# Two-layer graph convolution with residual LayerNorm, then shared and routed experts

A Trainium2 kernel in raw Bass, and a series of changes to it. Each change is traced through the code, then its result is given.

The kernel records one instruction list per engine; `do` adds a semaphore increment and returns a token, and `wait` turns tokens into semaphore waits. SP loads the weights through four raw buffers, and each unit is split into a high part by the scalar engine and a low part by the vector engine or Pool. For the graph layers, one-hot rows of 85 edge chunks pass through a ring of 15 slots, and the tensor engine accumulates them into an edge-count matrix in PSUM, skipping tiles a group does not touch by branching on loaded registers. The counts are transposed and multiplied with the transformed tokens, and the dictionary `free` keeps the last readers of each of the eight PSUM banks for the next writer to wait on. The expert part runs blocks of 128 tokens, those after the first under branches on each expert's token count, with `Skips` adding the semaphore increments of skipped blocks.

## The inputs

The reference program's inputs, by name, type and shape:

~~~text
x: float32 [625, 1024]
src: int32 [10625]
dst: int32 [10625]
L0_gnn_W_self0: float32 [1024, 1024]
L0_gnn_W_neigh0: float32 [1024, 1024]
L0_gnn_b0: float32 [1024]
L0_gnn_W_self1: float32 [1024, 1024]
L0_gnn_W_neigh1: float32 [1024, 1024]
L0_gnn_b1: float32 [1024]
L0_ffn_gate_w: float32 [8, 1024]
L0_ffn_experts_gate_up: float32 [8, 2816, 1024]
L0_ffn_experts_down: float32 [8, 1024, 1408]
L0_ffn_shared_gate_w: float32 [176, 1024]
L0_ffn_shared_up_w: float32 [176, 1024]
L0_ffn_shared_down_w: float32 [1024, 176]
L0_ffn_shared_expert_gate_w: float32 [1, 1024]
~~~

## The kernel

This version passes the check below. Parts that the changes do not touch are left out, as marked.

~~~python
import numpy as np
import concourse.bass as bass
from concourse import mybir
from contextlib import ExitStack, contextmanager
F32 = mybir.dt.float32
F32R = mybir.dt.float32r
F16 = mybir.dt.float16
I32 = mybir.dt.int32
ALU = mybir.AluOpType
ACT = mybir.ActivationFunctionType
AX = mybir.AxisListType
N = 625
TP = 125
NT = 5
D = 1024
KC = 8
NE = 8
NEDGE = 10625
EC = NEDGE // TP
GE = 5
NG = EC // GE
RING = 15
HW = 314
IC = 11
NB = 5
YROWS = 2 * N + NB * 128
UNIT = 2048
NRAW = 4
NHL = 2
SW = 362
EPS = 1e-5
class Counter:
    def __init__(self, sem, step=1):
        self.sem, self.step, self.n = sem, step, 0
    def now(self):
        return (self.sem, self.n)
class Engine:
    def __init__(self, sem, kind):
        self.main = Counter(sem)
        self.kind = kind
        self.ops = []
        self.top = self.ops
        self.seen = {}
        self.regs = None
    def wait(self, *tokens):
        for sem, n in tokens:
            if n > self.seen.get(id(sem), 0):
                self.seen[id(sem)] = n
                self.ops.append(lambda e, s=sem, v=n: e.wait_ge(s, v))
    def run(self, fn):
        self.ops.append(fn)
    def do(self, fn, counter=None):
        c = counter or self.main
        c.n += c.step
        self.ops.append(lambda e, s=c.sem, k=c.step: fn(e).then_inc(s, k))
        return (c.sem, c.n)
    def then(self, fn):
        self.wait(self.do(fn))
    @contextmanager
    def branch(self, cond):
        outer, seen = self.ops, dict(self.seen)
        self.ops = []
        yield
        outer.append((cond, self.ops))
        self.ops, self.seen = outer, seen
    @contextmanager
    def when(self, x, b):
        if b == 0:
            yield
        else:
            with self.branch(lambda: self.regs[x] > 128 * b):
                yield
    def replay(self, e):
        def go(ops):
            for op in ops:
                if isinstance(op, tuple):
                    cond, body = op
                    with e.If(cond()):
                        go(body)
                else:
                    op(e)
        go(self.top)
def build(nc, x, src, dst, b0, b1, wn0, ws0, wn1, ws1, sgu, sd, wgu, wd, out):
    ctx = ExitStack()
    with ctx:
        def sem(name):
            return ctx.enter_context(nc.semaphore(name))
        def sb(name, shape, dt):
            return ctx.enter_context(nc.sbuf_tensor(name, shape, dt))
# ... lines 90 to 93 left out
        zero16 = sb("zero16", [128, 128], F16)
        ones = sb("ones", [128, 128], F32)
        before = sb("before", [128, NE, NE], F32)
        stm = sb("stm", [128, NE, NE], F32)
        start = sb("start", [128, NE], F32)
        starti = sb("starti", [128, NE], I32)
        tokid = sb("tokid", [128, NT], F16)
        b0t = sb("b0t", [128, KC], F32)
        thr = sb("thr", [128, 4], F32)
        first = sb("lowest", [128, NG], F32)
        last = sb("highest", [128, NG], F32)
        ends = sb("ends", [128, 2], F32)
        over = sb("over", [128, 2, 4], F32)
        tiles = sb("tiles", [128, 2], F32)
        win = sb("win", [1, 2 * NG], I32)
        nsrcf = sb("nsrcf", [128, EC], F32)
        deg = sb("deg", [128, NT], F32)
        dinv = sb("dinv", [128, NT], F32)
        dinvT = sb("dinvT", [128, NT], F32)
        degmax = sb("degmax", [128, 1], F32)
        degtop = sb("degtop", [1, 1], I32)
        srcf = sb("srcf", [128, EC], F32)
        dstf = sb("dstf", [128, EC], F32)
        st = sb("st", [128, NT, 2, 6], F32)
        mv = sb("mv", [128, NT, 2], F32)
# ... lines 119 to 153 left out
        def at(name, shape, dt, offset):
            return nc.alloc_sbuf_tensor_at(name, shape, dt, offset=base + offset)
# ... lines 156 to 162 left out
        zh = at("zh", [128, KC, NT, 128], F32R, R2)
        zl = at("zl", [128, KC, NT, 128], F32R, R2 + 20480)
        yTh = at("yTh", [128, KC, 640], F32R, R2)
        yTl = at("yTl", [128, KC, 640], F32R, R2 + 20480)
        x2Th = at("x2Th", [128, KC, 640], F32R, R2)
        x2Tl = at("x2Tl", [128, KC, 640], F32R, R2 + 20480)
        ath = at("ath", [128, NT, 640], F32R, RA)
        atl = at("atl", [128, NT, 640], F32R, RA + 12800)
        an = at("an", [128, NT, 640], F32, XR)
        srci = at("srci", [128, EC], I32, XR + 16384)
        dsti = at("dsti", [128, EC], I32, XR + 16736)
        xres = at("xres", [128, NT, D], F32, XR)
        onehot = [at("ohA", [128, 10, 2, 640], F16, RA), at("ohB", [128, 4, 2, 640], F16, XR + 4096),
                  at("ohC", [128, 1, 2, 640], F16, RX)]
        away = [at("away0", [128, 640], F16, XR + 14336), at("away1", [128, 640], F16, RX + 2560)]
        ohs = [t[:, i, 0, :] for t, n in zip(onehot, (10, 4, 1)) for i in range(n)]
        ohd = [t[:, i, 1, :] for t, n in zip(onehot, (10, 4, 1)) for i in range(n)]
        r32 = [at(f"r32{i}", [128, 640], F32, RX + 2560 * i) for i in range(2)]
        b1t = at("b1t", [128, D], F32, RX)
        dinvB = at("dinvB", [128, 640], F32, RX + 5120)
        diag = at("diag", [128, NT, 128], F32, XR + 12800)
        x2 = [at(f"x2{i}", [128, D], F32, RX + 4096 * i) for i in range(2)]
        hsTh = at("hsTh", [128, 2, 640], F32R, RA)
        hsTl = at("hsTl", [128, 2, 640], F32R, RA + 5120)
        hs = at("hs", [128, NT, 176], F32, RA + 10240)
        sg = at("sg", [128, NT, 176], F32, R1 + 24576)
        Pm = at("Pm", [128, NT, 640], F16, R1 + 16384)
        gt = at("gt", [128, NT, NE, NE], F32, R1 + 36864)
        eq = at("eq", [128, NT, NE, NE], F32, R1 + 38144)
# ... lines 192 to 207 left out
        yhi = [at("yhi0", [128, NT, 512], F32, 97280), at("yhi1", [128, NT, 512], F32, R2)]
        at("end", [128, 8], F32, RX + 9216)
        ps = ctx.enter_context(nc.psum_tensor("ps", [128, 4096], F32))
        def bank(k):
            return ps[:, 512 * k:512 * k + 512]
        x2d = nc.dram_tensor("x2d", [N, D], F32, kind="Internal").ap()
        yd = nc.dram_tensor("yd", [YROWS, D], F32, kind="Internal").ap()
        yd_half = yd.rearrange("r (h c) -> (r h) c", h=2)
        accd = nc.dram_tensor("accd", [N, D], F32, kind="Internal").ap()
        pe, act, dve, pool, sp = (Engine(sem(f"s_{n}"), k) for n, k in (
            ("pe", mybir.EngineType.PE), ("act", mybir.EngineType.Activation), ("dve", mybir.EngineType.DVE),
            ("pool", mybir.EngineType.Pool), ("sp", mybir.EngineType.SP)))
        def registers(eng, into, ap, top=None):
            eng.run(lambda e: into.extend(nc.values_load_multi_w_load_instructions(
                ap, engines=[eng.kind], min_val=0 if top else None, max_val=top, bass_reorder=False)[1]))
        def dma_counter(name):
            return Counter(sem(name), 16)
        xt_ = "j p h -> p j h"
        x_t = x.rearrange("(j p) h -> p j h", p=TP)
        x2_t = x2d.rearrange("(j p) h -> p j h", p=TP)
        acc_t = accd.rearrange("(j p) h -> p j h", p=TP)
        out_t = out.rearrange("(j p) h -> p j h", p=TP)
        units = []
        for w in (wn0, ws0, wn1, ws1):
            for q in range(4):
                units.append((w[q // 2, q % 2] if len(w.shape) == 4 else w[q], 128, UNIT))
        units += [(sgu[0], 128, 4 * SW), (sgu[1], 128, 4 * SW), (sd, 128, UNIT)]
        U_SH = 16
        U_FF = 19
# ... lines 237 to 244 left out
        t_accd, last_z2 = [], []
        def slot(u):
            if u == U_FF - 1:
                return 3
            return u % 2 if u < U_FF else (u - U_FF) % 3
# ... lines 250 to 259 left out
        def load(u):
            ap, p, n = units[u]
            if u >= NRAW:
                sp.wait(conv_hi[u - NRAW], conv_lo[u - NRAW])
            loaded[u] = sp.do(lambda e: e.dma_start(raw[u % NRAW][0:p, 0:n], ap), raw_dma[u % NRAW])
        def convert(u, rest=None):
            rest = rest or dve
            if u >= len(units):
                return
            assert u == next_conv[0]
            next_conv[0] += 1
            load_ahead(u)
            _, p, n = units[u]
            r, h, l = raw[u % NRAW], wh[slot(u)], wl[slot(u)]
            act.wait(loaded[u])
            act.wait(*lay_there(u))
            rest.wait(*lay_there(u))
            conv_hi[u] = act.do(lambda e: e.activation(h[0:p, 0:n], r[0:p, 0:n], ACT.Copy))
            rest.wait(loaded[u], conv_hi[u])
            conv_lo[u] = rest.do(lambda e: e.tensor_tensor(l[0:p, 0:n], r[0:p, 0:n], h[0:p, 0:n].bitcast(F32),
                                                          ALU.subtract))
        next_load = [0]
        def load_ahead(u):
            while next_load[0] <= min(u + NRAW - 1, len(units) - 1):
                if next_load[0] >= NRAW and next_load[0] - NRAW not in conv_lo:
                    break
                load(next_load[0])
                next_load[0] += 1
# ... lines 288 to 308 left out
        t_const = pool.do(lambda e: e.affine_select(out=before[:, :, :], in_=before[:, :, :], compare_op=ALU.is_gt,
                                                    fill=0.0, base=0, pattern=[[1, NE], [-1, NE]],
                                                    channel_multiplier=0))
        def layer_norm_stats(src_ap, j):
            for half in range(2):
                half_stats(src_ap, j, half)
            return layer_norm_deviation(j)
        def half_stats(src_ap, j, half):
            dve.do(lambda e: e.bn_stats(st[0:TP, j, half, :], src_ap[:, 512 * half:512 * half + 512]))
        def layer_norm_deviation(j):
            dve.wait(dve.main.now())
            dve.then(lambda e: e.bn_aggr(mv[0:TP, j, :], st[0:TP, j, :, :]))
            t = dve.do(lambda e: e.tensor_scalar(sd_[0:TP, j:j + 1], mv[0:TP, j, 1:2], EPS, None, ALU.add))
            act.wait(t)
            t = act.do(lambda e: e.activation(sd_[0:TP, j:j + 1], sd_[0:TP, j:j + 1], ACT.Sqrt))
            return t
        def layer_norm_apply(dst_ap, src_ap, j, t):
            dve.wait(t)
            dve.then(lambda e: e.reciprocal(rs[0:TP, j:j + 1], sd_[0:TP, j:j + 1]))
            return dve.do(lambda e: e.tensor_scalar(dst_ap, src_ap, mv[0:TP, j, 0:1], rs[0:TP, j:j + 1],
                                                    ALU.subtract, ALU.mult))
        free = {k: () for k in range(8)}
        def split_from_psum(hi_ap, lo_ap, p_ap, ready, banks):
            act.wait(ready)
            th = act.do(lambda e: e.activation(hi_ap, p_ap, ACT.Copy))
            dve.wait(ready, th)
            tl = dve.do(lambda e: e.tensor_tensor(lo_ap, p_ap, hi_ap.bitcast(F32), ALU.subtract))
            for k in banks:
                free[k] = (th, tl)
            return th, tl
        def turn(src_ap, j, hT, lT, banks=(6, 7)):
            for q, k in enumerate(banks):
                pe.wait(*free[k])
                pe.wait(t_const)
                def mm(e, q=q, k=k):
                    for i in range(4):
                        r = e.transpose(bank(k)[:, TP * i:TP * i + TP], src_ap[:, 128 * (4 * q + i):128 * (4 * q + i) + 128],
                                        ident[0:TP, 0:TP])
                    return r
# ... lines 348 to 359 left out
        for j in range(NT + 2):
# ... lines 361 to 363 left out
            if j >= 2:
                pe.wait(t_norm[j - 2])
                t_hT = turn(h1[0:TP, j - 2, :], j - 2, hTh, hTl, (2 * j % 8, 2 * j % 8 + 1))
            if j < NT:
                t_norm[j] = layer_norm_apply(h1[0:TP, j, :], x1[0:TP, j, :], j, t_dev)
            if j == NT:
                convert(0)
        convert(1, pool)
        dve.wait(t_edges, t_const, t_pad)
        dve.do(lambda e: e.tensor_copy(srcf[0:TP, :], srci[0:TP, :]))
        dve.then(lambda e: e.tensor_copy(dstf[0:TP, :], dsti[0:TP, :]))
        t_nsrc = dve.do(lambda e: e.tensor_scalar(nsrcf[0:TP, :], srcf[0:TP, :], -1.0, None, ALU.mult))
        grouped = dstf[0:TP, :].rearrange("p (g c) -> p g c", c=GE)
        dve.do(lambda e: e.tensor_reduce(first[0:TP, :], grouped, AX.X, ALU.min))
        t_ends = dve.do(lambda e: e.tensor_reduce(last[0:TP, :], grouped, AX.X, ALU.max))
        t_tiles, t_win = [], []
        def ends_to_tiles():
            def ends_of_groups(e):
                e.transpose(bank(5)[0:NG, 0:TP], first[0:TP, :], ident[0:TP, 0:TP])
                return e.transpose(bank(5)[0:NG, 128:128 + TP], last[0:TP, :], ident[0:TP, 0:TP])
            pe.wait(t_ends, *free[5])
            dve.wait(pe.do(ends_of_groups))
            dve.do(lambda e: e.tensor_reduce(ends[0:NG, 0:1], bank(5)[0:NG, 0:TP], AX.X, ALU.min))
            dve.then(lambda e: e.tensor_reduce(ends[0:NG, 1:2], bank(5)[0:NG, 128:128 + TP], AX.X, ALU.max))
            dve.then(lambda e: e.tensor_tensor(over[0:NG], ends[0:NG, :].unsqueeze(2).to_broadcast([NG, 2, 4]),
                                               thr[0:NG, :].unsqueeze(1).to_broadcast([NG, 2, 4]), ALU.is_ge))
            t_tiles.append(dve.do(lambda e: e.tensor_reduce(tiles[0:NG, :], over[0:NG], AX.X, ALU.add)))
        def tiles_to_row():
            def row_of_tiles(e):
                e.transpose(bank(5)[0:1, 256:256 + NG], tiles[0:NG, 0:1], ident[0:NG, 0:NG])
                return e.transpose(bank(5)[0:1, 256 + NG:256 + 2 * NG], tiles[0:NG, 1:2], ident[0:NG, 0:NG])
            pe.wait(*t_tiles)
            dve.wait(pe.do(row_of_tiles))
            t_win.append(dve.do(lambda e: e.tensor_copy(win[:, :], bank(5)[0:1, 256:256 + 2 * NG])))
            free[5] = tuple(t_win)
        oh_t, oh_read, by_scalar = {}, {}, []
        def on_scalar(c):
            return c >= RING and (c % GE == 1 or (c % GE == 3 and c // GE % 2 == 0))
        def one_hots(cs):
            for c in cs:
                hot, src_ap, dst_ap = ohs[c % RING][0:TP, 0:626], srcf[0:TP, c:c + 1], dstf[0:TP, c:c + 1]
                if c >= RING:
                    dve.wait(oh_read[(c - RING) // GE])
                if on_scalar(c):
                    act.wait(oh_read[(c - RING) // GE], t_nsrc)
                    a = away[len(by_scalar) % 2][0:TP, 0:626]
                    act.wait(*by_scalar[-2:-1])
                    act.then(lambda e, c=c, a=a: e.activation(a, iota[0:TP, 0:626], ACT.Abs, bias=nsrcf[0:TP, c:c + 1]))
                    t = act.do(lambda e, hot=hot, a=a: e.activation(hot, a, ACT.Relu, bias=ones[0:TP, 0:1], scale=-1.0))
                    by_scalar.append(t)
                else:
                    t = dve.do(lambda e, hot=hot, src_ap=src_ap: e.tensor_scalar(hot, iota[0:TP, 0:626], src_ap, None,
                                                                                 ALU.is_equal))
                oh_t[c] = (t, dve.do(lambda e, c=c, dst_ap=dst_ap: e.tensor_scalar(
                    ohd[c % RING][0:TP, :], iota[0:TP, 0:640], dst_ap, None, ALU.is_equal)))
        def tokens_by_weights(u0, hT, lT, ready, evac):
            pe.wait(*ready)
            for half in range(2):
                for kq in range(2):
                    u = u0 + 2 * half + kq
                    pe.wait(conv_hi[u], conv_lo[u])
                    for j in range(NT):
                        if kq == 0:
                            pe.wait(*free[j])
                        def mm(e, half=half, kq=kq, j=j, u=u):
                            for i in range(4):
                                k = 4 * kq + i
                                a, b = hT[:, k, TP * j:TP * j + TP], lT[:, k, TP * j:TP * j + TP]
                                wv, wlv = (w[slot(u)][:, 512 * i:512 * i + 512] for w in (wh, wl))
                                first = k == 0
                                e.matmul(bank(j)[0:TP, :], a, wlv, start=first, stop=False)
                                e.matmul(bank(j)[0:TP, :], a, wv, start=False, stop=False)
                                r = e.matmul(bank(j)[0:TP, :], b, wv, start=False, stop=(k == KC - 1))
                            return r
                        t = pe.do(mm)
                        if kq == 1:
                            evac(half, j, t)
                    unit_done[u] = t
                    if u < 2:
                        (ends_to_tiles, tiles_to_row)[u]()
                    convert(u + 2)
                    if u < 4:
                        one_hots(range(RING * u // 4, RING * (u + 1) // 4))
        z_t = []
        def evac_z(half, j, t):
            z_t.extend(split_from_psum(zh[0:TP, 4 * half:4 * half + 4, j, :], zl[0:TP, 4 * half:4 * half + 4, j, :],
                                       bank(j)[0:TP, :].rearrange("p (a b) -> p a b", a=4), t, [j]))
        pe.wait(t_pad)
        tokens_by_weights(0, hTh, hTl, t_hT, evac_z)
        pool.wait(pool.do(lambda e: e.memset(xres[:, 0, :], 0.0)), unit_done[0])
        for i in range(10):
            t_zero = pool.do(lambda e, i=i: e.dma_start(yd[128 * i:128 * i + 128, :], xres[:, 0, :]), s_z)
        pe.wait(*t_win)
        lowest_highest = []
        for n in range(2):
            registers(pe, lowest_highest, win[:, NG * n:NG * n + NG])
        for k in range(8):
            pe.wait(*free[k])
        def zero_banks(e):
            for k in range(7):
                r = e.matmul(bank(k), zero16[:, :], iota[:, 0:512], start=True, stop=False, skip_group_check=True)
            return r
        pe.do(zero_banks)
        def count(e, g, t):
            a0, a1 = 640 * t, 640 * t + 2 * HW
            for c in range(GE * g, GE * g + GE):
                a = a0
                while a < a1:
                    z = min(a1, (a // 512 + 1) * 512)
                    e.matmul(ps[:, a:z], ohd[c % RING][0:TP, 128 * t:128 * t + 128], ohs[c % RING][0:TP, a - a0:z - a0],
                             start=False, stop=False, skip_group_check=True)
                    a = z
        for g in range(NG):
            one_hots(range(max(RING, GE * g), max(RING, GE * g + GE)))
            for c in range(GE * g, GE * g + GE):
                pe.wait(*oh_t[c])
            for t in range(NT):
                with pe.branch(lambda g=g, t=t: lowest_highest[g] < t + 1):
                    with pe.branch(lambda g=g, t=t: lowest_highest[NG + g] > t - 1):
                        pe.run(lambda e, g=g, t=t: count(e, g, t))
            oh_read[g] = pe.do(lambda e: e.matmul(bank(7)[:, 0:128], zero16[:, :], iota[:, 0:128], start=True, stop=True))
        def close_banks(e):
            for k in range(7):
                r = e.matmul(bank(k), zero16[:, :], iota[:, 0:512], start=False, stop=True, skip_group_check=True)
            return r
        dve.wait(pe.do(close_banks), t_zero)
        counts = ps[:, 0:640 * NT].rearrange("p (t s) -> p t s", t=NT)
        dve.then(lambda e: e.tensor_scalar(deg[:, :].unsqueeze(2), counts[:, :, 626:627], 1.0, None, ALU.max))
        t_deg = dve.main.now()
        act.wait(t_deg)
        an_t = [act.do(lambda e, t=t: e.activation(an[:, t, 0:626], counts[:, t, 0:626], ACT.Copy)) for t in range(NT)]
        for k, t in enumerate((0, 1, 2, 3, 3, 4, 4, 4)):
            free[k] = (an_t[t],)
        dve.then(lambda e: e.reciprocal(dinv[:, :], deg[:, :]))
        for t in range(NT):
            t_diag = dve.do(lambda e, t=t: e.tensor_scalar(diag[:, t, :], ident[:, :], dinv[:, t:t + 1], None, ALU.mult))
        t_degmax = dve.do(lambda e: e.tensor_reduce(degmax[:, :], deg[:, :], AX.X, ALU.max))
        big = []
        def products(first, low, last):
            pe.run(first)
            with pe.branch(lambda: big[0] > 256):
                pe.run(low)
            return pe.do(last)
        r_done, w_done = {}, {}
        dve.wait(t_small)
        act.wait(t_small)
        def own(o):
            u = 4 + o // 2
            ka = 4 * (o % 2)
            pe.wait(conv_hi[u], conv_lo[u], *free[ka], *free[ka + 1])
            def mm(e):
                for k in range(KC):
                    w0 = 1024 * (o % 2) + 128 * k
                    wv, wlv = (w[slot(u)][:, w0:w0 + 128] for w in (wh, wl))
                    for lhs, rhs in ((wv, hTh), (wv, hTl), (wlv, hTh)):
                        for q in range(2):
                            r = e.matmul(bank(ka + q)[:, 0:HW], lhs, rhs[:, k, HW * q:HW * q + HW],
                                         start=(k == 0 and lhs is wv and rhs is hTh),
                                         stop=(k == KC - 1 and lhs is wlv))
                return r
            t = pe.do(mm)
            if o % 2 == 1:
                unit_done[u] = t
                convert(u + 2)
        def others(o):
            ka = 4 * (o % 2)
            kn = ka + 2
            pe.wait(*free[kn], *free[kn + 1])
            def part(z, a, start, stop):
                def mm(e):
                    for s in range(NT):
                        for q in range(2):
                            r = e.matmul(bank(kn + q)[:, 0:HW], z[0:TP, o, s, :], a[0:TP, s, HW * q:HW * q + HW],
                                         start=(start and s == 0), stop=(stop and s == NT - 1))
                    return r
                return mm
            t = products(part(zh, ath, True, False), part(zh, atl, False, False), part(zl, ath, False, True))
            def in_two(ap):
                return ap[:, 0:2 * HW].rearrange("p (q n) -> p q n", q=2)
            def banks(k):
                return ps[:, 512 * k:512 * k + 1024].rearrange("p (q n) -> p q n", q=2)[:, :, 0:HW]
            r = r32[o % 2]
            if o >= 2:
                dve.wait(*r_done[o - 2])
            dve.wait(t, *t_dinvB)
            dve.then(lambda e: e.tensor_tensor(in_two(r), banks(kn), in_two(dinvB), ALU.mult))
            dve.then(lambda e: e.tensor_tensor(in_two(r), banks(ka), in_two(r), ALU.add))
            t = dve.main.now()
            for k in range(ka, ka + 4):
                free[k] = (t,)
            act.wait(t)
            th = act.do(lambda e: e.activation(yTh[:, o, 0:2 * HW], r[:, 0:2 * HW], ACT.Relu, bias=b0t[:, o:o + 1]))
            dve.wait(th)
            dve.then(lambda e: e.tensor_scalar(r[:, 0:2 * HW], r[:, 0:2 * HW], b0t[:, o:o + 1], 0.0, ALU.add, ALU.max))
            tl = dve.do(lambda e: e.tensor_tensor(yTl[:, o, 0:2 * HW], r[:, 0:2 * HW], yTh[:, o, 0:2 * HW].bitcast(F32),
                                                  ALU.subtract))
            r_done[o] = (th, tl)
        own(0)
        pe.wait(*an_t, t_diag, t_degmax)
        at_t, t_dinvB = [], []
        def turn_counts(s, k):
            pe.wait(*free[k], *free[k + 1])
            def mm(e):
                for t in range(NT):
                    r = e.transpose(ps[0:TP, 512 * k + 128 * t:512 * k + 128 * t + 128], an[:, t, TP * s:TP * s + TP],
                                    ident[:, :])
                return r
            t = pe.do(mm)
            at_t.extend(split_from_psum(ath[0:TP, s, :], atl[0:TP, s, :], ps[0:TP, 512 * k:512 * k + 640], t, [k, k + 1]))
            return t
        def spread_degrees(k):
            pe.wait(*free[k], *free[k + 1])
            def mm(e):
                for t in range(NT):
                    e.matmul(ps[:, 512 * k + 128 * t:512 * k + 128 * t + 128], ones[:, :], diag[:, t, :], start=True,
                             stop=True)
                return e.transpose(ps[0:1, 512 * k + 768:512 * k + 896], degmax[:, :], ident[:, :])
            t = pe.do(mm)
            act.wait(t)
            tb = act.do(lambda e: e.activation(dinvB[:, :], ps[:, 512 * k:512 * k + 640], ACT.Copy))
            dve.wait(t, tb)
            dve.do(lambda e: e.tensor_reduce(degmax[0:1, :], ps[0:1, 512 * k + 768:512 * k + 896], AX.X, ALU.max))
            dve.wait(dve.main.now())
            t = dve.do(lambda e: e.tensor_copy(degtop[:, :], degmax[0:1, :]))
            free[k] = free[k + 1] = (tb, t)
            t_dinvB.extend((tb, t))
        turn_counts(0, 4)
        turn_counts(1, 6)
        spread_degrees(2)
        turn_counts(2, 4)
        turn_counts(3, 6)
        t_an = turn_counts(4, 2)
        act.wait(t_an)
        t_xr = act.do(lambda e: e.dma_start(xres[0:TP, :, :], x_t), dma_counter("s_xr"))
        own(1)
        pe.wait(*at_t, *z_t, *t_dinvB)
        registers(pe, big, degtop[:, :])
        others(0)
        others(1)
        for o in range(2, KC):
            own(o)
            others(o)
        t_yT = [t for o in range(KC) for t in r_done[o]]
        z2_t = []
        def evac_z2(half, j, t):
            c = slice(512 * half, 512 * half + 512)
            z2_t.extend(split_from_psum(z2h[0:TP, j, c], z2l[0:TP, j, c], bank(j)[0:TP, :], t, [j]))
        act.wait(*t_yT)
        t_b1 = act.do(lambda e: e.dma_start(b1t[:, :], b1), dma_counter("s_b1"))
        pe.wait(*free[7])
        def token_degrees(e):
            for j in range(NT):
                r = e.matmul(bank(7)[0:TP, j:j + 1], dinvB[0:1, TP * j:TP * j + TP], ones[0:1, 0:1], start=True, stop=True)
            return r
        dve.wait(pe.do(token_degrees))
# ... lines 619 to 625 left out
        def evac_self(half, j, t):
            c = slice(512 * half, 512 * half + 512)
            dve.wait(t, t_xr)
            t = dve.do(lambda e: e.tensor_tensor(xres[0:TP, j, c], bank(j)[0:TP, :], xres[0:TP, j, c], ALU.add))
            free[j] = (t,)
            res_t[half, j] = t
# ... lines 632 to 635 left out
        def neighbours(j, half):
# ... lines 637 to 639 left out
            def part(a, z, start, stop):
                def mm(e):
                    for s in range(NT):
                        r = e.matmul(bank(k)[0:TP, :], a[0:TP, s, TP * j:TP * j + TP], z[0:TP, s, c],
                                     start=(start and s == 0), stop=(stop and s == NT - 1))
                    return r
                return mm
# ... lines 647 to 654 left out
        def norm_x2(j):
            t = layer_norm_deviation(j)
            if j >= 2:
                dve.wait(x2_sent[j - 2], x2_turned[j - 2])
            t = layer_norm_apply(x2[j % 2][0:TP, :], xres[0:TP, j, :], j, t)
            pool.wait(t)
            x2_sent[j] = pool.do(lambda e: e.dma_start(x2_t[:, j, :], x2[j % 2][0:TP, :]), s_x2[j % 2])
            return t
        def turn_x2(j, t):
            pe.wait(t)
            x2T_t[j] = turn(x2[j % 2][0:TP, :], j, x2Th, x2Tl)
            x2_turned[j] = pe.main.now()
        sh_t, lg_t, hs_t, hsT_t = {}, {}, {}, {}
        GB = (2, 3, 4, 5, 0)
        V = slice(0, TP)
        def shared_gate_up(j):
            k = GB[j]
            pe.wait(*x2T_t[j], *free[k])
            for u in (U_SH, U_SH + 1):
                pe.wait(conv_hi[u], conv_lo[u])
            def mm(e):
                o = bank(k)[V, 0:SW]
                for i in range(KC):
                    a_, b_ = (w[:, i, TP * j:TP * j + TP] for w in (x2Th, x2Tl))
                    s, c = slot(U_SH + i // 4), slice(SW * (i % 4), SW * (i % 4) + SW)
                    e.matmul(o, a_, wl[s][:, c], start=(i == 0), stop=False)
                    e.matmul(o, a_, wh[s][:, c], start=False, stop=False)
                    r = e.matmul(o, b_, wh[s][:, c], start=False, stop=(i == KC - 1))
                return r
# ... lines 684 to 687 left out
        def shared_silu(j):
            act.wait(lg_t[j])
            silu_t[j] = act.do(lambda e: e.activation(sg[V, j, :], bank(GB[j])[V, 0:176], ACT.Silu))
        def shared_product(j):
            k = GB[j]
            dve.wait(silu_t[j])
            hs_t[j] = dve.do(lambda e: e.tensor_tensor(hs[V, j, :], sg[V, j, :], bank(k)[V, 176:352], ALU.mult))
            free[k] = (hs_t[j],)
        def shared_turn(j, k):
            pe.wait(hs_t[j], *free[k])
            def mm(e):
                for c, n in ((0, 128), (1, 48)):
                    r = e.transpose(bank(k)[0:n, TP * c:TP * c + TP], hs[V, j, 128 * c:128 * c + n], ident[0:TP, 0:TP])
                return r
            t = pe.do(mm)
            act.wait(t)
            parts = [((slice(0, n), c, slice(TP * j, TP * j + TP)), bank(k)[0:n, TP * c:TP * c + TP])
                     for c, n in ((0, 128), (1, 48))]
            for o, p_ap in parts:
                th = act.do(lambda e, o=o, p_ap=p_ap: e.activation(hsTh[o], p_ap, ACT.Copy))
            dve.wait(t, th)
            for o, p_ap in parts:
                tl = dve.do(lambda e, o=o, p_ap=p_ap: e.tensor_tensor(hsTl[o], p_ap, hsTh[o].bitcast(F32),
                                                                      ALU.subtract))
            free[k] = (th, tl)
            hsT_t[j] = (th, tl)
        down_t = {}
        DOWN = ((1, 2), (3, 4), (5, 0), (1, 2), (3, 4))
        def shared_down(j):
            u = U_SH + 2
            pe.wait(conv_hi[u], conv_lo[u], *hsT_t[j])
            for half in range(2):
                k = DOWN[j][half]
                pe.wait(*free[k])
                def mm(e, half=half, k=k):
                    for c in range(2):
                        a_, b_ = (w[:, c, TP * j:TP * j + TP] for w in (hsTh, hsTl))
                        w0 = 1024 * c + 512 * half
                        wv, wlv = (w[slot(u)][:, w0:w0 + 512] for w in (wh, wl))
                        e.matmul(bank(k)[V, :], a_, wlv, start=(c == 0), stop=False)
                        e.matmul(bank(k)[V, :], a_, wv, start=False, stop=False)
                        r = e.matmul(bank(k)[V, :], b_, wv, start=False, stop=(c == 1))
                    return r
# ... lines 731 to 826 left out
        def slot_mask(x_):
            P = Pl if x_ else Pm
            if x_ > 1:
                dve.wait(p_done[x_ - 1])
            for j in range(NT):
                mask_t[x_] = dve.do(lambda e, j=j: e.tensor_scalar(P[V, j, :], iota[V, 1:641], posm[V, j, x_:x_ + 1],
                                                                   None, ALU.is_equal))
        def slot_list(x_, k):
            P = Pl if x_ else Pm
            pe.wait(mask_t[x_], *free[k])
            def mm(e):
                for b in range(NB):
                    o = bank(k)[:, NB * x_ + b:NB * x_ + b + 1]
                    for j in range(NT):
                        r = e.matmul(o, P[V, j, 128 * b:128 * b + 128], tokid[V, j:j + 1], start=(j == 0),
                                     stop=(j == NT - 1))
                return r
            p_done[x_] = pe.do(mm)
            dve.wait(p_done[x_])
            c = slice(NB * x_, NB * x_ + NB)
            idx_t[x_] = dve.do(lambda e: e.tensor_copy(idx[:, c], bank(k)[:, c]))
            free[k] = (idx_t[x_],)
        def load_counts(eng):
            eng.wait(t_ne)
            eng.regs = []
            registers(eng, eng.regs, ne[0:1, :])
        slot_mask(0)
        shared_turn(4, 7)
        slot_list(0, 6)
        load_counts(pool)
        def places():
            dve.wait(p_done[1])
            dve.do(lambda e: e.tensor_tensor(wt[V], sc[V], sel[V], ALU.mult))
            dve.do(lambda e: e.tensor_tensor(rows[V], pos[V], start[V, :].unsqueeze(1).to_broadcast([TP, NT, NE]),
                                             ALU.add))
            dve.then(lambda e: e.tensor_tensor(gtl[V], sel[V, :, :].unsqueeze(2).to_broadcast(S4), below, ALU.mult))
            dve.then(lambda e: e.tensor_reduce(nlow[V], gtl[V], AX.X, ALU.add))
            dve.then(lambda e: e.scalar_tensor_tensor(out=hi_[V], in0=nlow[V], scalar=0.5, in1=sel[V], op0=ALU.is_gt,
                                                      op1=ALU.mult))
            dve.then(lambda e: e.tensor_tensor(lo_[V], sel[V], hi_[V], ALU.subtract))
            for n, (m, v) in enumerate(((lo_, wt), (hi_, wt), (lo_, rows), (hi_, rows))):
# ... lines 868 to 877 left out
        s_acc = dma_counter("s_acc")
        def counters(eng, name, step=1):
            return [eng.main if eng and b == 0 else Counter(sem(f"s_{name}{b}"), step) for b in range(NB)]
        c_pe, c_act, c_dve = counters(pe, "peb"), counters(act, "actb"), counters(dve, "dveb")
# ... lines 882 to 884 left out
        class Skips:
            def __init__(self, x_, eng, cs):
                self.n = [c.n for c in cs]
                self.cs = cs
                for b in range(1, NB):
                    eng.wait(cs[b].now())
                    eng.run(lambda e, b=b: self.emit(e, eng, x_, b))
            def end(self):
                self.total = [c.n - n for c, n in zip(self.cs, self.n)]
            def emit(self, e, eng, x_, b):
                with e.If(eng.regs[x_] < 128 * b + 1):
                    if self.cs[b].step == 16:
                        e.inc_swdge_sem([self.cs[b].sem], [self.total[b]], mode="add")
                    else:
                        e.sem_inc(self.cs[b].sem, self.total[b])
# ... lines 900 to 902 left out
        def bank_free(k):
            return [t for ts in uses[k].values() for t in ts]
        def first_gathers(x_):
            sk = Skips(x_, pool, gat)
            pool.wait(idx_t[x_])
            for b in range(2):
                gather(x_, b)
            return sk
# ... lines 911 to 918 left out
        def turn_tokens(x_, b):
            with pe.when(x_, b), act.when(x_, b), dve.when(x_, b):
                pe.wait(gather_t[x_, b])
                for q in range(2):
                    k = 6 + q
                    pe.wait(*bank_free(k))
                    def mm(e, q=q, k=k):
                        for i in range(4):
                            r = e.transpose(bank(k)[:, 128 * i:128 * i + 128],
                                            Xg[b % 2][:, 128 * (4 * q + i):128 * (4 * q + i) + 128], ident[:, :])
                        return r
# ... lines 930 to 942 left out
        def main_bank(b, half):
            return half if b == 0 else b + 1
# ... lines 945 to 947 left out
        def put_sum(j):
            t_sum = shared_sum(j)
            pool.wait(t_sum)
            t_accd.append(pool.do(lambda e: e.dma_start(acc_t[:, j, :], xres[V, j, :]), s_acc))
# ... lines 952 to 982 left out
        def rows_written():
            return [c.now() for cs in ywr for c in cs]
        def turn_h(x_, c, b):
            k = 6 + (b + c) % 2
            pe.wait(mul_t[x_, c, b], *bank_free(k))
            tT[c, b] = pe.do(lambda e: e.transpose(bank(k)[:, 0:128], he[b][:, :], ident[:, :]), c_pe[b])
# ... lines 989 to 1012 left out
        for x_ in range(NE):
# ... lines 1014 to 1016 left out
            for c in range(IC):
                u = u0 + c
                pe.wait(conv_hi[u], conv_lo[u])
                if u > U_FF:
                    convert(u + 2)
                for b in range(NB - 1, -1, -1):
                    with pe.when(x_, b), act.when(x_, b), dve.when(x_, b):
# ... lines 1024 to 1027 left out
                        if c == 0:
                            pe.wait(*XT_t[x_, b, 0], *XT_t[x_, b, 1])
                        def mm(e, b=b, k=k, u=u):
                            o = bank(k)[:, 0:256]
                            for i in range(KC):
                                wv, wlv = (w[slot(u)][:, 256 * i:256 * i + 256] for w in (wh, wl))
                                e.matmul(o, XTh[:, b, i, :], wlv, start=(i == 0), stop=False)
                                e.matmul(o, XTh[:, b, i, :], wv, start=False, stop=False)
                                r = e.matmul(o, XTl[:, b, i, :], wv, start=False, stop=(i == KC - 1))
                            return r
# ... lines 1038 to 1056 left out
                if x_ + 1 < NE and c == 3:
                    dve.wait(*(rows_written() if x_ else t_accd))
                    slot_mask(x_ + 1)
                if x_ + 1 < NE and c == 5:
# ... lines 1061 to 1072 left out
            for half in range(2):
                for d in range(3):
                    u = u0 + IC + 3 * half + d
                    pe.wait(conv_hi[u], conv_lo[u])
                    convert(u + 2)
                    if x_ == NE - 1 and (half, d) == (0, 1):
                        pool.wait(loaded[len(units) - 1], t_gu_end, t_rows)
                        t_acc = pool.do(lambda e: e.dma_start(acc[V, :, :], acc_t), dma_counter("s_acc2"))
                        s_lo = dma_counter("s_lo")
# ... lines 1082 to 1094 left out
                    for b in range(NB - 1, -1, -1):
                        k = main_bank(b, half)
                        kb = (b, half) if b == 0 else (b, 0)
                        with pe.when(x_, b), act.when(x_, b), pool.when(x_, b):
                            if d == 0:
                                pe.wait(*bfree[kb])
                            pe.wait(*eT_t[x_, chunks[-1], b])
                            def mm(e, b=b, k=k, u=u, d=d, chunks=chunks):
                                for i, c in enumerate(chunks):
                                    wv, wlv = (w[slot(u)][:, 512 * i:512 * i + 512] for w in (wh, wl))
                                    e.matmul(bank(k), eTh[:, b, c, :], wlv, start=(c == 0), stop=False)
                                    e.matmul(bank(k), eTh[:, b, c, :], wv, start=False, stop=False)
                                    r = e.matmul(bank(k), eTl[:, b, c, :], wv, start=False, stop=(c == IC - 1))
                                return r
# ... lines 1109 to 1143 left out
def kernel(x, src, dst, L0_gnn_W_self0, L0_gnn_W_neigh0, L0_gnn_b0, L0_gnn_W_self1, L0_gnn_W_neigh1, L0_gnn_b1,
# ... lines 1145 to 1148 left out
    A = np.ascontiguousarray
    def halves(w):
        return A(np.asarray(w).reshape(2, 4, 128, 2, 512).transpose(3, 0, 2, 1, 4)).reshape(2, 2, 128, 2048)
    def columns(w):
        return A(np.asarray(w).reshape(8, 128, 4, 2, 128).transpose(2, 1, 3, 0, 4)).reshape(4, 128, 2048)
# ... lines 1154 to 1176 left out
    aps = {n: nc.dram_tensor(n, a.shape, mybir.dt.from_np(a.dtype), kind="ExternalInput").ap()
           for n, a in arrays.items()}
    out = nc.dram_tensor("out", (N, D), F32, kind="ExternalOutput").ap()
# ... lines 1180 to 1183 left out
~~~

## The check

Each version is built for the chip and then run in the instruction-level simulator with its race detector on. The run must end, and the outputs must be finite and agree with the reference within bounds. A version can fail by a data race (a PSUM bank conflict among them), a semaphore race, a deadlock, NaN or inf, wrong values, a read of memory that it has not written, or a refusal by the build. The simulator fills memory that was never written with NaN and refuses most reads of bytes that still belong to an earlier tile.

## Change 1, to the kernel above

This one passes the check and is taken as given; a later change starts from it.

~~~diff
--- before.py
+++ after.py
@@ -453,6 +453,31 @@
         pool.wait(pool.do(lambda e: e.memset(xres[:, 0, :], 0.0)), unit_done[0])
         for i in range(10):
             t_zero = pool.do(lambda e, i=i: e.dma_start(yd[128 * i:128 * i + 128, :], xres[:, 0, :]), s_z)
+        def own_place(o):
+            if o == 0:
+                return ps[:, 3200:3968].rearrange("p (q n) -> p q n", q=2)[:, :, 0:HW]
+            return ps[:, 2048 * (o % 2):2048 * (o % 2) + 1024].rearrange("p (q n) -> p q n", q=2)[:, :, 0:HW]
+        def own(o):
+            u = 4 + o // 2
+            pe.wait(conv_hi[u], conv_lo[u])
+            if o:
+                pe.wait(*free[4 * (o % 2)], *free[4 * (o % 2) + 1])
+            def mm(e, ks=range(KC)):
+                for k in ks:
+                    w0 = 1024 * (o % 2) + 128 * k
+                    wv, wlv = (w[slot(u)][:, w0:w0 + 128] for w in (wh, wl))
+                    for lhs, rhs in ((wv, hTh), (wv, hTl), (wlv, hTh)):
+                        for q in range(2):
+                            r = e.matmul(own_place(o)[:, q, :], lhs, rhs[:, k, HW * q:HW * q + HW],
+                                         start=(k == 0 and lhs is wv and rhs is hTh),
+                                         stop=(k == KC - 1 and lhs is wlv))
+                return r
+            if o == 0:
+                return mm
+            t = pe.do(mm)
+            if o % 2 == 1:
+                unit_done[u] = t
+                convert(u + 2)
         pe.wait(*t_win)
         lowest_highest = []
         for n in range(2):
@@ -473,6 +498,7 @@
                     e.matmul(ps[:, a:z], ohd[c % RING][0:TP, 128 * t:128 * t + 128], ohs[c % RING][0:TP, a - a0:z - a0],
                              start=False, stop=False, skip_group_check=True)
                     a = z
+        own_first = own(0)
         for g in range(NG):
             one_hots(range(max(RING, GE * g), max(RING, GE * g + GE)))
             for c in range(GE * g, GE * g + GE):
@@ -481,9 +507,12 @@
                 with pe.branch(lambda g=g, t=t: lowest_highest[g] < t + 1):
                     with pe.branch(lambda g=g, t=t: lowest_highest[NG + g] > t - 1):
                         pe.run(lambda e, g=g, t=t: count(e, g, t))
-            oh_read[g] = pe.do(lambda e: e.matmul(bank(7)[:, 0:128], zero16[:, :], iota[:, 0:128], start=True, stop=True))
+            if g % 2 == 0 and g < 2 * KC:
+                pe.run(lambda e, g=g: own_first(e, [g // 2]))
+            oh_read[g] = pe.do(lambda e: e.matmul(bank(6)[:, 448:512], zero16[:, :], iota[:, 0:64], start=False, stop=False,
+                                                 skip_group_check=True))
         def close_banks(e):
-            for k in range(7):
+            for k in range(8):
                 r = e.matmul(bank(k), zero16[:, :], iota[:, 0:512], start=False, stop=True, skip_group_check=True)
             return r
         dve.wait(pe.do(close_banks), t_zero)
@@ -491,8 +520,10 @@
         dve.then(lambda e: e.tensor_scalar(deg[:, :].unsqueeze(2), counts[:, :, 626:627], 1.0, None, ALU.max))
         t_deg = dve.main.now()
         act.wait(t_deg)
-        an_t = [act.do(lambda e, t=t: e.activation(an[:, t, 0:626], counts[:, t, 0:626], ACT.Copy)) for t in range(NT)]
-        for k, t in enumerate((0, 1, 2, 3, 3, 4, 4, 4)):
+        an_t = [act.do(lambda e, t=t: e.activation(an[:, t, 0:626], counts[:, t, 0:626], ACT.Copy))
+                for t in range(NT - 1)]
+        an_t.append(dve.do(lambda e: e.tensor_copy(an[:, NT - 1, 0:626], counts[:, NT - 1, 0:626])))
+        for k, t in enumerate((0, 1, 2, 3, 3, 4)):
             free[k] = (an_t[t],)
         dve.then(lambda e: e.reciprocal(dinv[:, :], deg[:, :]))
         for t in range(NT):
@@ -507,24 +538,6 @@
         r_done, w_done = {}, {}
         dve.wait(t_small)
         act.wait(t_small)
-        def own(o):
-            u = 4 + o // 2
-            ka = 4 * (o % 2)
-            pe.wait(conv_hi[u], conv_lo[u], *free[ka], *free[ka + 1])
-            def mm(e):
-                for k in range(KC):
-                    w0 = 1024 * (o % 2) + 128 * k
-                    wv, wlv = (w[slot(u)][:, w0:w0 + 128] for w in (wh, wl))
-                    for lhs, rhs in ((wv, hTh), (wv, hTl), (wlv, hTh)):
-                        for q in range(2):
-                            r = e.matmul(bank(ka + q)[:, 0:HW], lhs, rhs[:, k, HW * q:HW * q + HW],
-                                         start=(k == 0 and lhs is wv and rhs is hTh),
-                                         stop=(k == KC - 1 and lhs is wlv))
-                return r
-            t = pe.do(mm)
-            if o % 2 == 1:
-                unit_done[u] = t
-                convert(u + 2)
         def others(o):
             ka = 4 * (o % 2)
             kn = ka + 2
@@ -547,9 +560,9 @@
                 dve.wait(*r_done[o - 2])
             dve.wait(t, *t_dinvB)
             dve.then(lambda e: e.tensor_tensor(in_two(r), banks(kn), in_two(dinvB), ALU.mult))
-            dve.then(lambda e: e.tensor_tensor(in_two(r), banks(ka), in_two(r), ALU.add))
+            dve.then(lambda e: e.tensor_tensor(in_two(r), own_place(o), in_two(r), ALU.add))
             t = dve.main.now()
-            for k in range(ka, ka + 4):
+            for k in (kn, kn + 1, *((6, 7) if o == 0 else (ka, ka + 1))):
                 free[k] = (t,)
             act.wait(t)
             th = act.do(lambda e: e.activation(yTh[:, o, 0:2 * HW], r[:, 0:2 * HW], ACT.Relu, bias=b0t[:, o:o + 1]))
@@ -558,7 +571,6 @@
             tl = dve.do(lambda e: e.tensor_tensor(yTl[:, o, 0:2 * HW], r[:, 0:2 * HW], yTh[:, o, 0:2 * HW].bitcast(F32),
                                                   ALU.subtract))
             r_done[o] = (th, tl)
-        own(0)
         pe.wait(*an_t, t_diag, t_degmax)
         at_t, t_dinvB = [], []
         def turn_counts(s, k):
@@ -588,19 +600,21 @@
             free[k] = free[k + 1] = (tb, t)
             t_dinvB.extend((tb, t))
         turn_counts(0, 4)
-        turn_counts(1, 6)
+        turn_counts(1, 0)
         spread_degrees(2)
         turn_counts(2, 4)
-        turn_counts(3, 6)
-        t_an = turn_counts(4, 2)
+        turn_counts(3, 0)
+        t_an = turn_counts(4, 4)
         act.wait(t_an)
         t_xr = act.do(lambda e: e.dma_start(xres[0:TP, :, :], x_t), dma_counter("s_xr"))
         own(1)
         pe.wait(*at_t, *z_t, *t_dinvB)
         registers(pe, big, degtop[:, :])
         others(0)
+        own(2)
         others(1)
-        for o in range(2, KC):
+        others(2)
+        for o in range(3, KC):
             own(o)
             others(o)
         t_yT = [t for o in range(KC) for t in r_done[o]]
~~~

## Change 2, on top of change 1

~~~diff
--- before.py
+++ after.py
@@ -469,8 +469,9 @@
                     for lhs, rhs in ((wv, hTh), (wv, hTl), (wlv, hTh)):
                         for q in range(2):
                             r = e.matmul(own_place(o)[:, q, :], lhs, rhs[:, k, HW * q:HW * q + HW],
-                                         start=(k == 0 and lhs is wv and rhs is hTh),
-                                         stop=(k == KC - 1 and lhs is wlv))
+                                         start=(o > 0 and k == 0 and lhs is wv and rhs is hTh),
+                                         stop=(o > 0 and k == KC - 1 and lhs is wlv),
+                                         skip_group_check=(o == 0))
                 return r
             if o == 0:
                 return mm
@@ -485,7 +486,7 @@
         for k in range(8):
             pe.wait(*free[k])
         def zero_banks(e):
-            for k in range(7):
+            for k in range(8):
                 r = e.matmul(bank(k), zero16[:, :], iota[:, 0:512], start=True, stop=False, skip_group_check=True)
             return r
         pe.do(zero_banks)
~~~

The change has `zero_banks` cover bank 7 as well and issues every `own(0)` matmul with `start=False`, `stop=False` and the group check skipped. Two things are to be checked: whether `own(0)` finds zeroed, accumulating columns in both halves of `own_place(0)`, and whether those columns stay apart from those of `count` and the `oh_read` matmul in bank 6.

`own_place(0)` cuts `ps[:, 3200:3968]` into halves of 384 and uses 314 columns of each: 3200 to 3513 in bank 6 and 3584 to 3897 in bank 7. After `pe.wait(*free[k])` for all eight banks, `zero_banks` writes zeros over 512 columns and 128 partitions of each. The Trainium skill's page "PSUM — Partial Sum Buffer" says any matmul write sets the bits of its columns, and a matmul without `first_mm` adds where the bit is set. `own_first` runs at `g` = 0, 2, ..., 14, giving `k` = 0 to 7 and 48 matmuls. Each therefore adds to marked columns that began at zero, and `close_banks` issues a `stop=True` matmul on all eight banks.

In bank 6, tile 4 of `count` covers 2560 to 3187, so it uses columns 0 to 115. `own(0)` uses 128 to 441, and the `oh_read` matmul uses 448 to 511. The three ranges are disjoint. `count`, `own(0)`, `oh_read` and `close_banks` all pass `start=False`, so nothing clears the bank's bits after `zero_banks`, and every partial sum survives. For `o` above 0 the flags keep their former values.

Verdict: it passes the check.

Result: the version passed the check.

## Change 3, to the kernel above

~~~diff
--- before.py
+++ after.py
@@ -456,7 +456,7 @@
         pe.wait(*t_win)
         lowest_highest = []
         for n in range(2):
-            registers(pe, lowest_highest, win[:, NG * n:NG * n + NG])
+            registers(pe, lowest_highest, win[:, NG * n:NG * n + NG], NT - 1)
         for k in range(8):
             pe.wait(*free[k])
         def zero_banks(e):
~~~

The change gives the registers loaded from `win` into `lowest_highest` a range from 0 to `NT - 1` in place of no stated range. Two things are to be checked: whether both `pe.branch` conditions remain usable by `e.If` for every `t` under that range, and whether every value that `tiles` passes to `win` lies within it.

`branch` stores `cond`, and `replay` calls `e.If(cond())`. The comparisons are `lowest_highest[g] < t + 1`, against 1 to 5, and `lowest_highest[NG + g] > t - 1`, against -1 to 3; the diff alters neither. Under a range of 0 to 4 the first has both outcomes for `t` = 0 to 3 and is true for every value at `t` = 4. The second is true for every value at `t` = 0 and has both outcomes after that. The two constant cases are correct: no lowest tile lies above 4 and no highest tile lies below 0. So `count` runs for exactly the same tiles.

`over` holds four `is_ge` results, 0 or 1, for each group and each end. `tiles` is their sum along the last axis, so it is an integer from 0 to 4. `row_of_tiles` transposes those values and `tensor_copy` puts them into the int32 `win`; `pe.wait(*t_win)` stands before the load. With `NT` at 5 the stated maximum is 4, so every value lies in range.

Verdict: it passes the check.

Result: the version passed the check.

## Change 4, on top of change 2

~~~diff
--- before.py
+++ after.py
@@ -572,6 +572,7 @@
             tl = dve.do(lambda e: e.tensor_tensor(yTl[:, o, 0:2 * HW], r[:, 0:2 * HW], yTh[:, o, 0:2 * HW].bitcast(F32),
                                                   ALU.subtract))
             r_done[o] = (th, tl)
+        own(0)
         pe.wait(*an_t, t_diag, t_degmax)
         at_t, t_dinvB = [], []
         def turn_counts(s, k):
@@ -601,11 +602,11 @@
             free[k] = free[k + 1] = (tb, t)
             t_dinvB.extend((tb, t))
         turn_counts(0, 4)
-        turn_counts(1, 0)
+        turn_counts(1, 6)
         spread_degrees(2)
         turn_counts(2, 4)
-        turn_counts(3, 0)
-        t_an = turn_counts(4, 4)
+        turn_counts(3, 6)
+        t_an = turn_counts(4, 2)
         act.wait(t_an)
         t_xr = act.do(lambda e: e.dma_start(xres[0:TP, :, :], x_t), dma_counter("s_xr"))
         own(1)
~~~

The change adds a call of `own(0)` before the count transposes and moves three `turn_counts` calls, two to banks 6 and 7 and one to banks 2 and 3. Two things are to be checked: whether `own_place(0)` holds the complete `own(0)` sum when `others(0)` reads it, and whether the waits before each moved `turn_counts` cover the last readers of its banks.

In the version it starts from, `own` ends for `o == 0` with `return mm`, before `t = pe.do(mm)`. The added `own(0)` therefore issues no matmul, and its return value is dropped. The only sum is the one that `own_first` accumulated in the group loop, in columns 3200 to 3513 and 3584 to 3897. `turn_counts(1, 6)` writes `512 * k + 128 * t` for five `t`, columns 3072 to 3711 on partitions 0 to 124, and `turn_counts(3, 6)` writes them again. That covers all 314 columns of the first half and 128 of the second. `others(0)` comes afterwards and adds `own_place(0)`, so on those partitions, for tokens 0 to 441, it adds transposed edge counts in place of the self-weight product.

The moved calls wait on `free[6]`, `free[7]`, `free[2]` and `free[3]`, and `pe.wait(*an_t, t_diag, t_degmax)` covers the count readers. Those waits name readers already recorded. The reader of the `own(0)` sum is recorded later, so no entry holds the banks for it. Nothing races, but `yTh` and `yTl` for `o` = 0 are wrong and carry the error into the output.

Verdict: it gives wrong values.

Result: the version gave wrong values.

~~~text
output 0 (625, 1024): relative error 1.625e-01 (under 2e-2 is asked for); farthest at (360, 879): -1.0077335834503174 for -2.351776599884033
~~~
